# A change to a kernel

A Trainium2 kernel in raw Bass. Each change is traced through the code before it is run; then its result is given, and at the end why.

## The inputs

The reference program's inputs, by name, type and shape:

~~~text
x: float32 [6250, 128]
src: int32 [206250]
dst: int32 [206250]
edge_type_9: int32 [206250]
L0_gnn_W_msg: float32 [128, 128]
L0_gnn_b_msg: float32 [128]
L0_gnn_edge_embed: float32 [9, 128]
L0_gnn_W_ih: float32 [384, 128]
L0_gnn_W_hh: float32 [384, 128]
L0_gnn_b_ih: float32 [384]
L0_gnn_b_hh: float32 [384]
L1_gnn_fc_weight: float32 [128, 128]
L1_gnn_attn: float32 [1, 1, 128]
L1_gnn_eps: float32 [1]
~~~

## The kernel

This version passes the check below. Parts that the changes do not touch are left out, as marked.

~~~python
from contextlib import ExitStack, contextmanager
import concourse.bass as bass
from concourse import mybir
F32 = mybir.dt.float32
F16 = mybir.dt.float16
BF16 = mybir.dt.bfloat16
I32 = mybir.dt.int32
ALU = mybir.AluOpType
ACT = mybir.ActivationFunctionType
AX = mybir.AxisListType
RMAX = bass.bass_isa.ReduceOp.max
P = 128
CHUNK = 7
NC = 4
GROUP = CHUNK * NC
STEP = 4
NS = GROUP // STEP
# ... lines 18 to 22 left out
W = 6
CG = P // W
ROWS = CG * W
GB = ROWS // CG
# ... lines 27 to 36 left out
def graph_layers(nc, x, src, dst, edge_type, W_msg, b_msg, edge_embed, W_ih, W_hh, b_ih, b_hh,
                 fc_weight, attn, eps, out):
    N, D = x.shape
    E = src.shape[0]
    NT = edge_embed.shape[0]
    assert D == P and W_ih.shape == (3 * D, D)
    NG = -(-E // (P * GROUP))
    TILES = NG * GROUP
# ... lines 45 to 49 left out
    MAXB = NG * SPANS
    KW = -(-(MAXB + 1) // P)
    GC = NG - GATHERED
    BESIDE = GATHERED - 1
    CT = GC * GROUP
    CGN = CT // CG
    NBK = -(-CT // ROWS)
    CTX = NBK * P
    LO = P - NT
    HI = -(-N // LO)
    HW = HI * W
# ... lines 61 to 64 left out
    assert N + P <= NPAD + 1 and HW <= 512 and PW <= 512 and NBK <= 16 and 3 * CTX + TILES + -(-TILES // 2) <= N // NODES * D
    assert 4 * CTX + TILES <= NPAD
# ... lines 67 to 69 left out
    first_of = nc.dram_tensor("first_of", [1, P * KW], I32).ap()
    column_of = nc.dram_tensor("column_of", [1, P * KW], I32).ap()
    first_row = nc.dram_tensor("first_row", [1, P * KW], F32).ap()
    dst_rows = nc.dram_tensor("dst_rows", [P, TILES], F32).ap()
    NBT = -(-TILES // P)
    dst_row = nc.dram_tensor("dst_row", [1, NBT * P * P], F32).ap()
    x_rows = nc.dram_tensor("x_rows", [N, 3 * D], BF16).ap()
    src_rows = nc.dram_tensor("src_rows", [P, TILES], I32).ap()
    type_rows = nc.dram_tensor("type_rows", [P, TILES], F16).ap()
    dst_left = nc.dram_tensor("dst_left", [TILES, P], F32).ap()
    with ExitStack() as whole:
# ... lines 81 to 110 left out
        dl = sb("dl", [P, GROUP], F32)
# ... lines 112 to 125 left out
        def column(eng, k):
            return eng.value_load(column_of[:, bass.ds(k, 1)], min_val=0, max_val=TILES - GROUP)
        layer0 = whole.enter_context(ExitStack())
        codes_f = sb("codes_f", [P, HW], F16, layer0)
        iota_h = sb("iota_h", [P, P], F16, layer0)
        x_parts = sb("x_parts", [P, HI, XROW], BF16, layer0)
        first_k = sb("first_k", [P, KW], F32, layer0)
        first_ki = sb("first_ki", [P, KW], I32, layer0)
        column_ki = sb("column_ki", [P, KW], I32, layer0)
# ... lines 135 to 137 left out
        with ExitStack() as ph:
# ... lines 139 to 147 left out
            dst_i = sb("dst_i", [P, TILES], I32, ph)
            dst_t = flat_nodes[:, 3 * CTX:3 * CTX + TILES]
            type_i = sb("type_i", [P, TILES], I32, ph)
            src_i = sums[:, 4 * CTX:4 * CTX + TILES].bitcast(I32)
            type_h = flat_nodes[:, 3 * CTX + TILES:3 * CTX + TILES + -(-TILES // 2)].bitcast(F16)[:, 0:TILES]
            iota_i = sb("iota_i", [P, P], I32, ph)
            codes_i = sb("codes_i", [P, HW], I32, ph)
            row_i = sb("row_i", [P, 2], I32, ph)
# ... lines 156 to 164 left out
            last_past = sb("last_past", [P, KW], F32, ph)
            raw = sb("raw", [P, 8, D], F32, ph)
            bmsg = sb("bmsg", [NT, D], F32, ph)
            far = sb("far", [P, GROUP], F32, ph)
            ext = sb("ext", [P, 2 * NG + 1], F32, ph)
            ext_all = sb("ext_all", [P, 2 * NG + 1], F32, ph)
            span_f = sb("span_f", [P, NG], F32, ph)
            span_i = sb("span_i", [P, NG], I32, ph)
            win_i = sb("win_i", [P, NG], I32, ph)
            low = sb("low", [P, NG], F32, ph)
            step = sb("step", [P, NG], F32, ph)
            nwin = sb("nwin", [P, NG], F32, ph)
            upto = sb("upto", [P, NG], F32, ph)
            unit = sb("unit", [P, NG], F32, ph)
            k_i = sb("k_i", [P, KW], I32, ph)
            k_f = sb("k_f", [P, KW], F32, ph)
            of_k = sb("of_k", [P, 3, KW], F32, ph)
            both = work[:, 0:2 * KW * NG].rearrange("p (u k g) -> p u k g", u=2, g=NG)
            past, prod = both[:, 0, :, :], both[:, 1, :, :]
            t_ps = psum("t_ps", [P, 4, 512], F32, ph)
            w_ps = psum("w_ps", [P, 8, D], F32, ph)
            small_ps = psum("small_ps", [P, 512], F32, ph)
            tiles_set = sem("tiles_set")
            tiles_in = sem("tiles_in")
            edges_in = sem("edges_in")
            stage_set = sem("stage_set")
            stage_in = [sem(f"stage_in{i}") for i in range(2)]
            weights_in = sem("weights_in")
            small_in = sem("small_in")
            iota_done = sem("iota_done")
            zeroed = sem("zeroed")
            select_done = sem("select_done")
            heads_done = sem("heads_done")
            parts_set = sem("parts_set")
            pads_done = sem("pads_done")
            base_done = sem("base_done")
            head_summed = sem("head_summed")
            coding = sem("coding")
            low_done = sem("low_done")
            code_done = sem("code_done")
            kind_done = sem("kind_done")
            left_done = sem("left_done")
            dst_done = sem("dst_done")
            kind_cut = sem("kind_cut")
            turned = sem("turned0")
            turned_out = sem("turned_out")
            hi_cut = sem("hi_cut")
            mid_cut = sem("mid_cut")
            rest_cut = sem("rest_cut")
            lo_cut = sem("lo_cut")
            tables_done = sem("tables_done")
            prep = sem("prep")
            ext_done = sem("ext_done")
            ext_reduced = sem("ext_reduced")
            w_turned = sem("w_turned")
            w_copied = sem("w_copied")
            full = NG - 1
            rem = E - full * P * GROUP
            rp, rl = rem // GROUP, rem % GROUP
            n_edge_dmas = 3 * ((full > 0) + (rp > 0) + (rl > 0))
            bf, br = CT // ROWS, CT % ROWS
            xf, xr = N // LO, N % LO
            half_b = [(0, HI // 2), (HI // 2, HI)]
            def in_banks(b):
                return t_ps[:, b // 4, b % 4 * ROWS:(b % 4 + 1) * ROWS]
            with nc.Block() as block:
                @block.sync
                def _(sp):
                    sp.wait_ge(tiles_set, 1)
                    for j, edges in ((1, dst), (0, src), (2, edge_type)):
                        sp.dma_start(tiles_i[0:ROWS, j, 0:bf, :],
                                     edges[0:bf * ROWS * P].rearrange("(b p e) -> p b e", p=ROWS, e=P)
                                     ).then_inc(tiles_in, 16)
                        if br:
                            sp.dma_start(tiles_i[0:br, j, bf, :],
                                         edges[bf * ROWS * P:CT * P].rearrange("(p e) -> p e", e=P)
                                         ).then_inc(tiles_in, 16)
                    sp.wait_ge(stage_set, 2)
                    for i, (b0, b1) in enumerate(half_b):
                        bm = min(b1, xf)
                        sp.dma_start(stage[0:LO, b0:bm, :],
                                     x[b0 * LO:bm * LO, :].rearrange("(b p) f -> p b f", p=LO)
# ... lines 247 to 267 stand in the diff
                    if br:
                        sp.dma_start(dst_left[bf * ROWS:CT, :], left_f[0:br, bf, :]).then_inc(left_out, 16)
                    sp.wait_ge(dst_done, 1)
                    sp.dma_start(dst_left[CT:TILES, :].rearrange("t e -> (t e)").rearrange("(g p j) -> p g j", p=P,
                                                                                       j=GROUP),
                                 dst_t[:, CT:TILES].rearrange("p (g j) -> p g j", j=GROUP)).then_inc(left_out, 16)
                    sp.dma_start(dst_rows, dst_t[:]).then_inc(dst_out, 16)
                    sp.dma_start(src_rows, src_i[:]).then_inc(dst_out, 16)
                    sp.wait_ge(kind_cut, 1)
                    sp.dma_start(type_rows, type_h[:]).then_inc(dst_out, 16)
                    for i, (b0, b1) in enumerate(half_b):
                        bm = min(b1, xf)
                        sp.wait_ge(lo_cut, i + 1)
                        sp.dma_start(x_rows[b0 * LO:bm * LO, :].rearrange("(b p) f -> p b f", p=LO),
                                     x_parts[0:LO, b0:bm, 0:3 * D]).then_inc(x_out, 16)
                    if xr:
                        sp.dma_start(x_rows[xf * LO:N, :], x_parts[0:xr, xf, 0:3 * D]).then_inc(x_out, 16)
                    sp.wait_ge(tables_done, 3)
                    for to, table_k in ((first_of, first_ki), (column_of, column_ki), (first_row, first_k)):
                        sp.dma_start(to.rearrange("o (p w) -> (o p) w", w=KW), table_k[:]).then_inc(tables_out, 16)
# ... lines 288 to 293 stand in the diff
                    pool.memset(ident[:], 0.0).then_inc(zeroed, 1)
                    pool.memset(head_of[:], 0.0).then_inc(zeroed, 1)
                    pool.memset(spread_of[:], 0.0).then_inc(zeroed, 1)
                    pool.wait_ge(zeroed, 3)
                    pool.affine_select(out=ident[:], in_=ident[:], compare_op=ALU.not_equal, fill=1.0, base=0,
                                       pattern=[[-1, P]], channel_multiplier=1).then_inc(select_done, 1)
                    pool.affine_select(out=head_of[:], in_=head_of[:], compare_op=ALU.not_equal, fill=1.0, base=0,
                                       pattern=[[-CG, GB], [0, CG]], channel_multiplier=1).then_inc(heads_done, 1)
# ... lines 302 to 312 stand in the diff
                    pool.wait_ge(ext_done, 5)
                    pool.partition_all_reduce(ext_all[:], ext[:], P, RMAX).then_inc(ext_reduced, 1)
                @block.scalar
                def _(act):
                    act.dma_start(raw[:, 0, :], W_msg).then_inc(weights_in, 16)
                    act.dma_start(raw[:, 1, :], fc_weight).then_inc(weights_in, 16)
                    act.dma_start(raw[:, 2:5, :], W_ih.rearrange("(g h) k -> h g k", g=3)).then_inc(weights_in, 16)
                    act.dma_start(raw[:, 5:8, :], W_hh.rearrange("(g h) k -> h g k", g=3)).then_inc(weights_in, 16)
                    with nc.allow_non_contiguous_dma(reason="bias columns, 768 elements"):
                        act.dma_start(bih[:], b_ih.rearrange("(g h) -> h g", g=3)).then_inc(small_in, 16)
                        act.dma_start(bhh[:], b_hh.rearrange("(g h) -> h g", g=3)).then_inc(small_in, 16)
                    act.dma_start(table[:], edge_embed).then_inc(small_in, 16)
                    act.dma_start(bmsg[:], b_msg.rearrange("(o f) -> o f", o=1).to_broadcast([NT, D])
                                  ).then_inc(small_in, 16)
                    act.dma_start(a_all[:], attn.rearrange("a b f -> (a b) f").to_broadcast([P, D])
# ... lines 328 to 333 stand in the diff
                        rest = NBK % 4 * ROWS
                        if rest:
                            act.copy(tab[:, j, whole_banks * 4 * ROWS:NBK * ROWS], t_ps[:, whole_banks, 0:rest])
                        act.copy(tab[:, j, 0:whole_banks * 4 * ROWS].rearrange("p (b c) -> p b c", b=whole_banks),
                                 t_ps[:, 0:whole_banks, 0:4 * ROWS]).then_inc(turned_out, 1)
                    def cut_high(i):
                        b0, b1 = half_b[i]
                        act.wait_ge(stage_in[i], 16 * (1 + (i == 1 and xr > 0)))
                        act.copy(x_parts[0:LO, b0:b1, 0:D], stage[0:LO, b0:b1, :]).then_inc(hi_cut, 1)
                    def cut_mid(i):
                        b0, b1 = half_b[i]
                        act.wait_ge(rest_cut, i + 1)
                        act.copy(x_parts[0:LO, b0:b1, D:2 * D], stage[0:LO, b0:b1, :]).then_inc(mid_cut, 1)
                    act.wait_ge(w_turned, 8)
                    act.copy(wT[:, 0:4, :], w_ps[:, 0:4, :]).then_inc(w_copied, 1)
                    act.copy(wT[:, 4:8, :], w_ps[:, 4:8, :]).then_inc(w_copied, 1)
                    act.wait_ge(parts_set, 2)
                    cut_high(0)
                    copy_table(0)
                    cut_high(1)
                    cut_mid(0)
                    copy_table(1)
                    cut_mid(1)
                    copy_table(2)
                @block.tensor
                def _(pe):
                    def turn(what):
                        for b in range(NBK):
                            t = pe.transpose(in_banks(b), what[:, b, :], ident[0:ROWS, 0:ROWS])
                        t.then_inc(turned, 1)
                    pe.wait_ge(weights_in, 64)
                    pe.wait_ge(select_done, 1)
                    for i in range(8):
                        pe.transpose(w_ps[:, i, :], raw[:, i, :], ident[:]).then_inc(w_turned, 1)
                    pe.wait_ge(heads_done, 2)
                    pe.wait_ge(base_done, 2)
                    pe.matmul(small_ps[0:ROWS, 0:NBK], head_of[0:ROWS, :, :].rearrange("p g t -> p (g t)"),
                              base_f[0:ROWS, :], start=True, stop=True).then_inc(head_summed, 1)
                    pe.matmul(small_ps[0:1, 128:128 + NBK * GB], ones[0:ROWS, :],
                              heads[0:ROWS, :, :].rearrange("p b g -> p (b g)"), start=True, stop=True
                              ).then_inc(head_summed, 1)
                    pe.wait_ge(low_done, 1)
                    turn(low_f)
                    pe.wait_ge(base_done, 4)
                    for g in range(GB):
                        mm = pe.matmul(small_ps[0:ROWS, 256 + g * NBK:256 + (g + 1) * NBK],
                                       spread_of[0:ROWS, g, :, :].rearrange("p t d -> p (t d)"),
                                       from_head[0:ROWS, :], start=True, stop=True)
                    mm.then_inc(head_summed, 1)
                    pe.wait_ge(code_done, 1)
                    pe.wait_ge(turned_out, 1)
                    turn(code)
                    pe.wait_ge(kind_done, 1)
                    pe.wait_ge(turned_out, 2)
                    turn(kind_f)
                @block.vector
                def _(dve):
                    last = slice(full * GROUP, TILES)
                    dve.memset(tiles_i[:, :, NBK - 1, :], 0).then_inc(tiles_set, 1)
                    dve.memset(src_i[:, last], 0).then_inc(pads_done, 1)
                    dve.memset(dst_i[:, last], -1).then_inc(pads_done, 1)
                    dve.memset(type_i[:, last], 0).then_inc(pads_done, 1)
                    dve.memset(tab[:, :, CT:], 0.0)
                    dve.memset(ones[:], 1.0)
                    dve.memset(unit[:], 1.0)
                    dve.memset(step[:], 0.0)
                    dve.memset(ext[:], 0.0).then_inc(ext_done, 1)
                    dve.wait_ge(iota_done, 4)
                    dve.tensor_copy(iota_f[:], iota_i[:])
                    dve.tensor_copy(iota_h[:], iota_i[:])
                    dve.tensor_copy(codes_f[:], codes_i[:])
                    dve.tensor_copy(k_f[:], k_i[:])
                    dve.tensor_copy(row_f[:, 0:1], row_i[:, 0:1])
                    dve.tensor_scalar(row_i[:, 1:2], row_i[:, 0:1], 43.0, None, ALU.mult).then_inc(coding, 1)
                    dve.wait_ge(coding, 1)
                    dve.tensor_single_scalar(row_i[:, 1:2], row_i[:, 1:2], 8, ALU.arith_shift_right
                                             ).then_inc(coding, 1)
                    dve.wait_ge(coding, 2)
                    dve.scalar_tensor_tensor(out=row_f[:, 1:2], in0=row_i[:, 1:2], scalar=-float(W),
                                             in1=row_f[:, 0:1], op0=ALU.mult, op1=ALU.add).then_inc(coding, 1)
                    dve.wait_ge(select_done, 1)
# ... lines 415 to 424 left out
                    dve.wait_ge(heads_done, 2)
# ... lines 426 to 475 left out
                    dve.wait_ge(edges_in, 16 * n_edge_dmas)
                    dve.tensor_copy(dst_t[:], dst_i[:]).then_inc(dst_done, 1)
                    dve.tensor_scalar(type_h[:], type_i[:], 0.0, float(NT - 1), ALU.max, ALU.min
# ... lines 479 to 482 left out
                    dve.tensor_reduce(ext[:, NG:2 * NG], dst_t[:].rearrange("p (g j) -> p g j", j=GROUP),
                                      AX.X, ALU.max).then_inc(ext_done, 1)
                    dve.tensor_reduce(ext[:, 0:NG], dst_t[:].rearrange("p (g j) -> p g j", j=GROUP),
# ... lines 486 to 493 left out
                    dve.tensor_reduce(ext[:, full:full + 1], far[:], AX.X, ALU.min).then_inc(ext_done, 1)
# ... lines 495 to 525 left out
                    by_body = [P, KW, NG]
# ... lines 527 to 548 left out
                    dve.tensor_scalar(column_ki[:], of_k[:, 0, :], float(NG - 1), float(GROUP), ALU.min, ALU.mult
# ... lines 550 to 557 left out
        with layer0 as ph:
            cols_sb = work[:, 0:HI * ROWS].bitcast(BF16).rearrange("p (u h c) -> p u h c", u=2, c=ROWS)
            left = sb("left", [P, RING, P], BF16, ph)
            right = sb("right", [P, RING, HW], BF16, ph)
# ... lines 562 to 570 left out
            dst_now = sb("dst_now", [P, GROUP], F32, ph)
            type_now = sb("type_now", [P, GROUP], F16, ph)
# ... lines 573 to 605 left out
            TILE_AT = {SPACE * u + 5 + (SPACE - 6) * n // GROUP: (u, n) for u in range(PER_ROUND) for n in range(GROUP)}
# ... lines 607 to 611 left out
            assert len(TILE_AT) == GROUP * PER_ROUND and max(TILE_AT) < 2 * CG * ROUND
# ... lines 613 to 623 left out
            with nc.Block() as block:
                @block.sync
                def _(sp):
# ... lines 627 to 632 left out
                    with every_left(sp) as k:
                        at_body = sp.snap(body, min_val=0, max_val=P * KW - 1)
# ... lines 635 to 637 left out
                        sp.dma_start(dst_now[:], dst_left[bass.ds(col, GROUP), :].rearrange("t e -> (t e)")
                                     .rearrange("(p j) -> p j", j=GROUP)).then_inc(body_in, 16)
                        sp.dma_start(type_now[:], type_rows[:, bass.ds(col, GROUP)]).then_inc(body_in, 16)
# ... lines 641 to 676 left out
                def _(dve):
                    def columns_of(g, h):
                        dve.tensor_copy(now[:, h, :, :], tab[:, :, bass.ds(CG * g, CG)]).then_inc(now_done, 1)
                    def add_group(g, at):
                        dve.wait_ge(posted, g + 3)
                        dve.wait_ge(added, 2 * g + 2)
                        dve.tensor_tensor(sums[:, bass.ds(at, P)], sums[:, bass.ds(at, P)], out_ps[:, 0:P], ALU.add
                                          ).then_inc(added, 1)
                        dve.tensor_tensor(counts[:, bass.ds(at, P)], counts[:, bass.ds(at, P)],
# ... lines 686 to 715 left out
                    def add_body(j, at, groups):
# ... lines 717 to 719 left out
                        dve.tensor_tensor(sums[:, bass.ds(at, P)], sums[:, bass.ds(at, P)], body_ps[:, 0:P], ALU.add
                                          ).then_inc(body_added, 1)
                        dve.tensor_tensor(counts[:, bass.ds(at, P)], counts[:, bass.ds(at, P)],
# ... lines 723 to 728 left out
                    def make_pair(k, first, p=None, r=None):
                        for h in range(2):
# ... lines 731 to 734 left out
                            at = None if first else base_of(g - 2)
# ... lines 736 to 768 left out
                            if not first:
                                add_group(g - 2, at)
# ... lines 771 to 795 left out
                def _(act):
# ... lines 797 to 804 left out
                    def copy_pair(k, first, p=None, r=None):
                        for h in range(2):
                            g = 2 * k + h
                            for t in range(CG):
# ... lines 809 to 812 left out
                                act.copy(cols_sb[:, h, :, t * W:(t + 1) * W],
                                         c_ps[:, (CG * h + t) % CB, 0:HW].rearrange("p (h d) -> p h d", d=W)
# ... lines 815 to 834 left out
                def _(pe):
# ... lines 836 to 853 left out
                    def sum_tile(j, n):
# ... lines 855 to 860 left out
                        mm = pe.matmul(sum_ps[:, 0:PW], hot[:, c % 2, i, :], got[:, c, i, 0:PW],
                                       start=(n == 0), stop=(n == GROUP - 1))
# ... lines 863 to 872 left out
                    def count_pair(k, first, p=None, r=None):
                        steps = CG - BLOCKS
                        for h in range(2):
                            g = 2 * k + h
                            for t in range(CG):
# ... lines 878 to 881 left out
                                pe.matmul(c_ps[:, (CG * h + t) % CB, 0:HW], left[:, s, :], right[:, s, :],
# ... lines 883 to 910 left out
                    with every_rest(pe) as k:
                        for n in range(GROUP):
# ... lines 913 to 1064 left out
        with ExitStack() as ph:
# ... lines 1066 to 1068 left out
            dst_f = sb("dst_f", [P, TILES], F32, ph)
# ... lines 1070 to 1075 left out
            full_b, last_m = TILES // P, TILES % P
# ... lines 1077 to 1089 left out
            with nc.Block() as block:
# ... lines 1091 to 1115 left out
                def _(pe):
                    pe.sem_inc(p_done, 2)
                    for q in range(NQ):
                        b = q % 2
                        if q == min(2, NQ - 1):
                            pe.wait_ge(d_in, 16)
                            for j in range(NBT):
                                m = min(P, TILES - j * P)
# ... lines 1124 to 1181 left out
        with ExitStack() as ph:
# ... lines 1183 to 1189 left out
            dl_in = sb("dl_in", [P, GROUP], F32, ph)
# ... lines 1191 to 1231 left out
            with nc.Block() as block:
                @block.sync
                def _(sp):
# ... lines 1235 to 1242 left out
                    def load_window(h, at):
                        sp.dma_start(win[:, h, :, :].rearrange("p s f -> p (s f)"), parts[bass.ds(at, P), :]
# ... lines 1245 to 1253 left out
                    with every_body(sp) as k:
# ... lines 1255 to 1260 left out
                        sp.dma_start(dl_in[:], dst_rows[:, bass.ds(col, GROUP)]).then_inc(body_in, 16)
# ... lines 1262 to 1299 left out
                def _(dve):
                    def weigh(c, n):
                        dve.wait_ge(w_done, n + 3)
                        for i in range(STEP):
                            at = c * STEP + i
                            m = dve.tensor_scalar(whot[:, c, i, :], iota_f[:], dl[:, at:at + 1], w_s[:, c, i:i + 1],
# ... lines 1306 to 1323 left out
                    def add_body(at, k):
                        dve.wait_ge(summed, NS * k + NS)
                        dve.tensor_tensor(sums[:, bass.ds(at, P)], sums[:, bass.ds(at, P)],
# ... lines 1327 to 1470 left out
        with ExitStack() as ph:
# ... lines 1472 to 1486 left out
            with nc.Block() as block:
# ... lines 1488 to 1545 left out
                def _(sp):
# ... lines 1547 to 1551 left out
                    for at in range(0, ft, 4):
                        m = min(4, ft - at)
                        wait_for(at + m)
                        sp.dma_start(out[at * NODES:(at + m) * NODES, :].rearrange("(t p) f -> p t f", p=NODES),
                                     nodes[:, at:at + m, :]).then_inc(stored, 16)
# ... lines 1557 to 1562 left out
_INS = ['x', 'src', 'dst', 'edge_type_9', 'L0_gnn_W_msg', 'L0_gnn_b_msg', 'L0_gnn_edge_embed', 'L0_gnn_W_ih',
# ... lines 1564 to 1579 left out
~~~

## The check

Each version is built for the chip and then run in the instruction-level simulator with its race detector on. The run must end, and the outputs must be finite and agree with the reference within bounds. A version can fail by a data race, a semaphore race, a deadlock, NaN or inf, wrong values, a read of memory that it has not written, or a refusal by the build. The simulator fills memory that was never written with NaN and refuses most reads of bytes that still belong to an earlier tile.

## Change 1, to the kernel above

~~~diff
--- before.py
+++ after.py
@@ -247,21 +247,6 @@
                                      ).then_inc(stage_in[i], 16)
                     if xr:
                         sp.dma_start(stage[0:xr, xf, :], x[xf * LO:N, :]).then_inc(stage_in[1], 16)
-                    sp.wait_ge(pads_done, 3)
-                    for tab_i, edges in ((dst_i, dst), (src_i, src), (type_i, edge_type)):
-                        if full:
-                            sp.dma_start(tab_i[:, 0:full * GROUP].rearrange("p (g j) -> p g j", j=GROUP),
-                                         edges[0:full * P * GROUP].rearrange("(g p j) -> p g j", p=P, j=GROUP)
-                                         ).then_inc(edges_in, 16)
-                        at = full * P * GROUP
-                        if rp:
-                            sp.dma_start(tab_i[0:rp, full * GROUP:TILES],
-                                         edges[at:at + rp * GROUP].rearrange("(p j) -> p j", j=GROUP)
-                                         ).then_inc(edges_in, 16)
-                        if rl:
-                            sp.dma_start(tab_i[rp:rp + 1, full * GROUP:full * GROUP + rl],
-                                         edges[at + rp * GROUP:E].rearrange("(p j) -> p j", p=1)
-                                         ).then_inc(edges_in, 16)
                     sp.wait_ge(left_done, 1)
                     sp.dma_start(dst_left[0:bf * ROWS, :].rearrange("(b p) e -> p b e", p=ROWS),
                                  left_f[:, 0:bf, :]).then_inc(left_out, 16)
@@ -288,6 +273,10 @@
                 @block.gpsimd
                 def _(pool):
                     pool.memset(stage[:, HI - 1, :], 0.0).then_inc(stage_set, 1)
+                    pool.iota(iota_i[:], pattern=[[1, P]], base=0, channel_multiplier=0).then_inc(iota_done, 1)
+                    pool.iota(codes_i[:], pattern=[[1, HW]], base=1, channel_multiplier=0).then_inc(iota_done, 1)
+                    pool.iota(row_i[:, 0:1], pattern=[[1, 1]], base=0, channel_multiplier=1).then_inc(iota_done, 1)
+                    pool.iota(k_i[:], pattern=[[1, KW]], base=0, channel_multiplier=KW).then_inc(iota_done, 1)
                     pool.wait_ge(stage_set, 1)
                     pool.memset(stage[96:P, 0:HI - 1, :], 0.0).then_inc(stage_set, 1)
                     pool.wait_ge(stage_set, 2)
@@ -302,11 +291,8 @@
                     pool.affine_select(out=spread_of[:], in_=spread_of[:], compare_op=ALU.not_equal, fill=1.0,
                                        base=0, pattern=[[-CG, GB], [-1, CG], [0, W]], channel_multiplier=1
                                        ).then_inc(heads_done, 1)
-                    pool.iota(iota_i[:], pattern=[[1, P]], base=0, channel_multiplier=0).then_inc(iota_done, 1)
-                    pool.iota(codes_i[:], pattern=[[1, HW]], base=1, channel_multiplier=0).then_inc(iota_done, 1)
-                    pool.iota(row_i[:, 0:1], pattern=[[1, 1]], base=0, channel_multiplier=1).then_inc(iota_done, 1)
-                    pool.iota(k_i[:], pattern=[[1, KW]], base=0, channel_multiplier=KW).then_inc(iota_done, 1)
-                    pool.wait_ge(iota_done, 4)
+                    pool.wait_ge(select_done, 1)
+                    pool.wait_ge(heads_done, 2)
                     pool.memset(x_parts[96:P, :, :].rearrange("p b c -> p (b c)").bitcast(F32), 0.0
                                 ).then_inc(parts_set, 1)
                     pool.wait_ge(parts_set, 1)
@@ -328,6 +314,21 @@
                                   ).then_inc(small_in, 16)
                     act.dma_start(c_x[:], eps.rearrange("(o f) -> o f", o=1).to_broadcast([NODES, 1])
                                   ).then_inc(small_in, 16)
+                    act.wait_ge(pads_done, 3)
+                    for tab_i, edges in ((dst_i, dst), (src_i, src), (type_i, edge_type)):
+                        if full:
+                            act.dma_start(tab_i[:, 0:full * GROUP].rearrange("p (g j) -> p g j", j=GROUP),
+                                         edges[0:full * P * GROUP].rearrange("(g p j) -> p g j", p=P, j=GROUP)
+                                         ).then_inc(edges_in, 16)
+                        at = full * P * GROUP
+                        if rp:
+                            act.dma_start(tab_i[0:rp, full * GROUP:TILES],
+                                         edges[at:at + rp * GROUP].rearrange("(p j) -> p j", j=GROUP)
+                                         ).then_inc(edges_in, 16)
+                        if rl:
+                            act.dma_start(tab_i[rp:rp + 1, full * GROUP:full * GROUP + rl],
+                                         edges[at + rp * GROUP:E].rearrange("(p j) -> p j", p=1)
+                                         ).then_inc(edges_in, 16)
                     def copy_table(j):
                         act.wait_ge(turned, j + 1)
                         whole_banks = NBK // 4
~~~

### Trace

1. The hunks, in order.
- Hunk 1: the sync block loses `sp.wait_ge(pads_done, 3)` and the edge loads into `dst_i`, `src_i`, `type_i` (`edges_in`).
- Hunk 2: four `pool.iota` (`iota_i`, `codes_i`, `row_i`, `k_i`; `iota_done`) move up behind the first `stage` memset.
- Hunk 3: their old place and `pool.wait_ge(iota_done, 4)` go; `pool.wait_ge(select_done, 1)` and `pool.wait_ge(heads_done, 2)` stand before the `x_parts` memset.
- Hunk 4: the edge loads reappear on `act`, behind `act.wait_ge(pads_done, 3)`.

2. Edge loads against the pad memsets. DVE writes `src_i[:, last]`, `dst_i[:, last]`, `type_i[:, last]`, each with `.then_inc(pads_done, 1)`. The `rp` and `rl` loads overwrite `full * GROUP:TILES`, the same columns. The act wait for 3 needs all three increments and precedes every load. These memsets come before DVE's first wait, so no cycle forms through act.

3. Counts. With `full`, `rp`, `rl` all nonzero, each table gets 3 DMAs: 48 after `dst_i`'s share, 96, then 144. `n_edge_dmas` = 9 and `dve.wait_ge(edges_in, 16 * n_edge_dmas)` asks for 144, the full total. The Trainium skill, "DMA: Bandwidth & Descriptors", puts ACT and SP both on HWDGE and warns that only the full count means landed. These are plain I32 copies with the access patterns as before, legal on ACT.

4. What did sp lose? `sp.dma_start(src_rows, src_i[:])` reads `src_i`, once loaded from sp's own queue. Does it now race the act loads? It follows `sp.wait_ge(dst_done, 1)`. `dst_done` comes from `dve.tensor_copy(dst_t[:], dst_i[:])`, behind the wait for 144, which covers the `src_i` loads and, through act's wait, the pads. `type_rows` waits on `kind_cut` and reads `type_h`, made after that same wait. The removed `pads_done` wait guarded nothing else that is printed on sp.

5. The moved iotas on Pool. Their outputs are four separate `sb` tensors, and they have no inputs. The neighbours write `stage`. `stage_set` still goes 1, wait 1, 2, wait 2. The iotas increment only `iota_done`, to 4, and `dve.wait_ge(iota_done, 4)` precedes every printed read of the four. DVE's later write `row_i[:, 1:2]` is a different column and sits behind that wait too. Pool's lines after the iotas print no read of them.

6. What did the old `iota_done` wait buy DVE? The iotas stood behind the `ident`, `head_of`, `spread_of` memsets, `pool.wait_ge(zeroed, 3)`, `pool.wait_ge(stage_set, 2)` and the selects. Passing the wait therefore implied `zeroed` at 3 and `stage_set` at 2. That link is gone. Does DVE touch those buffers on its strength? The lines between `iota_done` and `select_done` touch only `iota_f`, `iota_h`, `codes_f`, `k_f`, `row_f`, `row_i` and the iota outputs. Then come `dve.wait_ge(select_done, 1)` and `dve.wait_ge(heads_done, 2)`. The `ident` select issues after both Pool waits, so `select_done` at 1 restores both implications. A read of `head_of` between those two DVE waits would matter; lines 415 to 424 are left out.

7. The new Pool waits. `select_done` gets one increment, from the `ident` select; `heads_done` gets two, from the `head_of` and `spread_of` selects. All three are issued earlier on Pool, behind `zeroed` at 3, which Pool itself supplies. Each wait names the full total, so no different increments can meet it, and neither hangs. PE and DVE wait for the same values.

8. Is the `x_parts` memset still ordered? The Trainium skill, "GPSIMD Engine Reference", warns that consecutive Pool instructions are no barrier between the cores. The memset writes `x_parts[96:P]`, a `layer0` tensor of its own, which no iota or select names. The two new waits also complete the selects first. Its consumer keeps `act.wait_ge(parts_set, 2)` before `cut_high(0)`. Pool no longer waits for the iotas itself on `iota_done`; DVE does, and `ext_done` at 5 reaches Pool from DVE code after that wait.

9. Act's neighbours. Before the loads stand the `small_in` DMAs, a different semaphore and different destinations. After them comes `act.wait_ge(w_turned, 8)`, fed by PE from `weights_in` at 64 and `select_done`, neither dependent on `edges_in`. The loads are issued before any act wait on DVE's later work (`rest_cut`), so the wait for 144 can always be met.

10. Timing of the aliased target. `src_i` is `sums[:, 4 * CTX:4 * CTX + TILES]`. The loads can now start before `stage_set` at 2, which preceded them on sp. Could `tiles_i` or `stage` overlap these bytes? Their definitions, lines 139 to 147, are left out. The printed offset and `assert 4 * CTX + TILES <= NPAD` give `src_i` its own range above `4 * CTX`. No allocation changes.

11. Weighing. No printed access lost its order, every wait names a full count, and no cycle appears. The riskiest new access is sp's read of `src_i` after loads from another queue, closed by `sp.wait_ge(dst_done, 1)` behind `dve.wait_ge(edges_in, 16 * n_edge_dmas)`. What remains is a possible race in unprinted DVE lines that leaned on the old `iota_done` position. The forecast is a pass.

Verdict before the run: it passes the check (chance of passing: 85 in 100).

### Result

The version failed with a data race.

~~~text
RaceCondition: Serialization hazard (Pool instruction with Q7 core 6 writing SBUF partitions 96-111 then Pool instruction with Q7 core 0 writing SBUF partitions 96-111): the earlier instruction is Pool instruction #10 and engine Pool is only synchronized with Pool instructions through #5 when the current instruction issues; two Q7 cores both reading, or both writing, the same 16 SBUF partitions at the same time can corrupt data and hang the Pool engine (seen on trn2 hardware). Make the Pool engine wait for the earlier instruction's completion before it issues the current one.
Earlier instruction:
I-87 :  PL Iota out=[dt.int32@k_i_set:[[23, 128], [1, 23]]] pattern=[[1, 23]] base=0 channel_multiplier=23  update:S[iota_done]++1
Current instruction:
I-89 :  PL Memset wait:S[stage_set]>=1 out=[dt.float32@small_rows_set+651264:[[6784, 32], [1, 6656]]] mode=Const constant=0  update:S[stage_set]++1
~~~

## Trying a fix

The message pairs Pool instruction #10, the iota of `k_i` (I-87), with the memset of `stage[96:P, 0:HI - 1, :]` (I-89). The iota starts at partition 0, so core 6 writes partitions 96-111. The memset starts at partition 96, and cores count from there, so core 0 writes the same 96-111. Its wait, `stage_set` >= 1, is met by the first `stage` memset, issued before the iotas, so Pool is synchronized only through #5. Hunk 2 put the iotas between that memset and this one. Separate buffers do not help, since the clash is over partitions. A repair must have all four iotas complete before the partition-96 memset. `pool.wait_ge(iota_done, 4)` there does that and keeps the iotas early. The `x_parts[96:P]` memset, the same shape, already waits for the selects.

~~~diff
--- before.py
+++ after.py
@@ -279,4 +279,5 @@
                     pool.iota(k_i[:], pattern=[[1, KW]], base=0, channel_multiplier=KW).then_inc(iota_done, 1)
                     pool.wait_ge(stage_set, 1)
+                    pool.wait_ge(iota_done, 4)
                     pool.memset(stage[96:P, 0:HI - 1, :], 0.0).then_inc(stage_set, 1)
                     pool.wait_ge(stage_set, 2)
~~~

All four `iota_done` increments come from Pool instructions issued before the new wait, so 4 is the full total and no cycle forms. The iotas and the first `stage` memset are then complete before cores shift to start partition 96. `stage_set` at 2 guards the later memsets, and the select waits guard `x_parts`. The remaining risk is an access in left-out DVE lines that leaned on the old position of the iotas. A pass is expected. Chance of passing: 87 in 100.

The patched version passed the check.

The run confirms that the added wait ends the reported clash and that no other fault shows under this check; the patched version was not run on a chip. The patch cures the fault, since Pool completes all four iotas before the memset at partition 96 issues. It gives up only their overlap with that memset. The text before this run says that a repair must have the iotas complete before the partition-96 memset. That is too strong: the original kernel issues them after that memset and behind `pool.wait_ge(stage_set, 2)`, which keeps the two apart as well. The hunks were not tested singly.

## Why change 1 failed

The deciding rule comes from the message: two Q7 cores may not both write the same 16 partitions at once, and here the two tensors differ. The Trainium skill, "GPSIMD Engine Reference", agrees that consecutive Pool instructions are no barrier.

In the original kernel the only Pool instruction printed before the `stage[96:P]` memset was the first `stage` memset, and `pool.wait_ge(stage_set, 1)` completed it. The message reports corruption and hangs on trn2, and a chip was not run.

The trace in hindsight. Step 5 went wrong: "Their outputs are four separate `sb` tensors, and they have no inputs. The neighbours write `stage`." The quoted sentences hold, but the step took them to mean that Pool instructions on different tensors need no order, and never compared partition ranges.

The printed code held the sign. `pool.wait_ge(iota_done, 4)` stood on Pool before the `x_parts[96:P, :, :]` memset, which names no iota output. The change replaced it with waits on selects that this memset does not name either. Step 6 asked only what DVE lost.

Step 8 noted "Pool no longer waits for the iotas itself" and accepted DVE's wait instead, which holds back Pool only through `ext_done`, after the two `[96:P]` memsets. Its first reason, "a `layer0` tensor of its own", is no protection; the waits are.

The count of 144 in step 3 holds. The DVE race feared in step 11 did not show in the patched version, which keeps the early iotas. Step 11 was wrong that "No printed access lost its order": `pool.wait_ge(stage_set, 2)` had kept the iotas apart from the `stage[96:P]` memset, and the move took that away. It was also wrong to name sp's read of `src_i` as the riskiest access and to leave only unprinted DVE lines in doubt: the fault lay between two printed Pool lines.

To carry over. When Pool compute instructions whose operands start at different partitions, such as 0 and `[96:P]`, come to stand near each other in either order, work out which Q7 core serves which partitions in each. If two different cores would both write, or both read, the same 16 partitions, Pool must wait for the earlier instruction's completion before it issues the later one, even on unrelated tensors. A Pool wait on its own semaphore with no visible data reason should be explained before it is removed.
